# AdaLN linear attention with a top-2 mixture-of-experts feed-forward layer

A Trainium2 kernel in Tile, and a series of changes to it. Each change is traced through the code, then its result is given.

For each of two batches, `phase_a` walks eight blocks of 512 tokens: VectorE takes the layer statistics, TensorE transposes and projects, ScalarE modulates, and the key-value state is summed into `acc`. `phase_b` then computes queries, attention and the output projection, adds the projection into the resident `xt`, stores that to `out`, writes the second norm to `h2_d`, and `route` scatters token numbers and weights into `map_d`. After both batches a table of 39 expert blocks is built; for each, `fetch` gathers tokens and weights, `gate` computes the gated activations, and `linear_out` adds the result into `out` by indirect DMA. Tiles come from pools in which one tag owns a fixed number of slots, and the framework derives all semaphores from the reads and writes of each tile.

## The inputs

The reference program's inputs, by name, type and shape:

~~~text
L0_attn_x: float32 [2, 4096, 512]
L0_attn_w_qkv: float32 [1536, 512]
L0_attn_w_proj: float32 [512, 512]
L0_attn_b_proj: float32 [512]
L0_ffn_router_logits: float32 [512, 8]
L0_ffn_gating_einsum: float32 [8, 2, 512, 512]
L0_ffn_linear: float32 [8, 512, 512]
L0_ffn_per_expert_scale: float32 [8]
L0_ffn_router_scale: float32 [512]
L0_c: float32 [2, 512]
L0_wmod: float32 [512, 3072]
~~~

## The kernel

This version passes the check below.

~~~python
from contextlib import ExitStack
import concourse.bass as bass
import concourse.tile as tile
from concourse import mybir
from concourse.bass import IndirectOffsetOnAxis
from concourse.masks import make_identity
from concourse._compat import with_exitstack
FP = mybir.dt.float32
I32 = mybir.dt.int32
AF = mybir.ActivationFunctionType
ALU = mybir.AluOpType
AX = mybir.AxisListType
PSUM = bass.MemoryType.PSUM
DRAM = bass.MemoryType.DRAM
P = 128
B, N, C = 2, 4096, 512
HEADS, HD = 16, 32
E, TOPK, H = 8, 2, 512
KC = C // P
HC = H // P
TB = 512
NT = TB // P
NTOK = B * N
NBLK = N // TB
GH = P // HD
CAP = NTOK
NEB = (NTOK * TOPK) // TB + E - 1
LN_EPS = 1e-5
RMS_EPS = 1e-6
DEN_EPS = 1e-15
MASKED = -3.0e38
@with_exitstack
def adaln_linear_attention_moe_kernel(
    ctx: ExitStack,
    tc: tile.TileContext,
    x: bass.AP,
    wqkv: bass.AP,
    wproj: bass.AP,
    bproj: bass.AP,
    rlog: bass.AP,
    wgate: bass.AP,
    wlin: bass.AP,
    pes: bass.AP,
    rscale: bass.AP,
    cond: bass.AP,
    wmod: bass.AP,
    out: bass.AP,
):
    nc = tc.nc
    const = ctx.enter_context(tc.tile_pool(name="const", bufs=1))
    dram = ctx.enter_context(tc.tile_pool(name="dram", bufs=1, space=DRAM))
    h2_d = dram.tile([NTOK + TB, C], FP, tag="h2d", name="h2_d")
    map_d = dram.tile([E * CAP + TB, 2], FP, tag="mapd", name="map_d")
    ident = const.tile([P, P], FP, tag="ident", name="ident")
    make_identity(nc, ident)
    ones = const.tile([P, P], FP, tag="ones", name="ones")
    nc.gpsimd.memset(ones, 1.0)
    upper = const.tile([P, P], FP, tag="upper", name="upper")
    nc.gpsimd.affine_select(
        out=upper, in_=ones, compare_op=ALU.is_gt, fill=0.0, base=0,
        pattern=[[1, P]], channel_multiplier=-1,
    )
    head_mask = const.tile([P, GH], FP, tag="hmask", name="head_mask")
    nc.gpsimd.affine_select(
        out=head_mask, in_=ones[:, 0:GH], compare_op=ALU.is_ge, fill=0.0, base=0,
        pattern=[[-HD, GH]], channel_multiplier=1,
    )
    nc.gpsimd.affine_select(
        out=head_mask, in_=head_mask, compare_op=ALU.is_ge, fill=0.0, base=HD - 1,
        pattern=[[HD, GH]], channel_multiplier=-1,
    )
    eps_ln = const.tile([P, 1], FP, tag="epsln", name="eps_ln")
    nc.gpsimd.memset(eps_ln, LN_EPS)
    eps_rms = const.tile([P, 1], FP, tag="epsrms", name="eps_rms")
    nc.gpsimd.memset(eps_rms, RMS_EPS)
    def iota(shape, pattern, mult, tag, pool=const):
        ti = pool.tile(shape, I32, tag=tag + "i", name=tag + "_i")
        nc.gpsimd.iota(ti, pattern=pattern, base=0, channel_multiplier=mult)
        tf = pool.tile(shape, FP, tag=tag, name=tag)
        nc.vector.tensor_copy(tf, ti)
        return tf
    iota_e = iota([P, E], [[1, E]], 0, "iota_e")
    iota_e8 = const.tile([P, E], FP, tag="iota_e8", name="iota_e8")
    nc.vector.tensor_scalar(iota_e8, iota_e, float(E), None, ALU.add)
    iota_tok = iota([P, TOPK, NT], [[0, TOPK], [1, NT]], NT, "iota_tok")
    with tc.tile_pool(name="pad", bufs=1) as padp:
        padi = padp.tile([P, TB], I32, tag="padi", name="padi")
        nc.gpsimd.iota(padi, pattern=[[1, TB]], base=NTOK, channel_multiplier=0)
        padm = padp.tile([P, TB, 2], FP, tag="padm", name="padm")
        nc.gpsimd.memset(padm, 0.0)
        nc.vector.tensor_copy(padm[:, :, 0], padi)
        zeros = padp.tile([P, NT * C], FP, tag="zeros", name="zeros")
        nc.vector.memset(zeros, 0.0)
        nc.sync.dma_start(
            out=map_d[0 : P * TB, :].rearrange("(p j) s -> p (j s)", j=TB),
            in_=padm.rearrange("p j s -> p (j s)"),
        )
        nc.sync.dma_start(
            out=map_d[E * CAP : E * CAP + TB, :].rearrange("(o j) s -> o (j s)", o=1),
            in_=padm[0:1].rearrange("p j s -> p (j s)"),
        )
        for dst in (h2_d, out):
            nc.sync.dma_start(
                out=dst[NTOK : NTOK + TB, :].rearrange("(p t) c -> p (t c)", t=NT),
                in_=zeros,
            )
    cum = const.tile([P, E], FP, tag="cum", name="cum")
    nc.vector.memset(cum, 0.0)
    gb = const.tile([P, B, C], FP, tag="gb", name="gb")
    with ExitStack() as st:
        wp = st.enter_context(tc.tile_pool(name="w", bufs=1))
        xp = st.enter_context(tc.tile_pool(name="xp", bufs=1))
        wk = st.enter_context(tc.tile_pool(name="wk", bufs=2))
        sm = st.enter_context(tc.tile_pool(name="sm", bufs=2))
        ps_t = st.enter_context(tc.tile_pool(name="ps_t", bufs=2, space=PSUM))
        ps_m = st.enter_context(tc.tile_pool(name="ps_m", bufs=5, space=PSUM))
        ps_s = st.enter_context(tc.tile_pool(name="ps_s", bufs=1, space=PSUM))
        def big(name):
            return wk.tile([P, KC, TB], FP, tag="big", name=name, bufs=4)
        def bank(name):
            return ps_m.tile([P, 512], FP, tag="mm", name=name)
        xblk = {}
        def load_x(b, i):
            r0 = b * N + i * TB
            xt = xp.tile([P, NT, C], FP, tag="x", name=f"x_{b}_{i}", bufs=NBLK)
            nc.sync.dma_start(
                out=xt, in_=x[r0 : r0 + TB, :].rearrange("(p t) c -> p t c", t=NT)
            )
            xblk[(b, i)] = xt
        cnd = wp.tile([P, KC, B], FP, tag="cnd", name="cnd")
        nc.sync.dma_start(out=cnd, in_=cond)
        load_x(0, 0)
        def load_mod(m):
            wm = big(f"wm_{m}")
            nc.sync.dma_start(
                out=wm,
                in_=wmod[:, m * C : (m + 1) * C].rearrange("(k p) n -> p k n", p=P),
            )
            return wm
        wm_sa = load_mod(0)
        wm_ca = load_mod(1)
        wqkv_sb = wp.tile([P, KC, 3 * C], FP, tag="wqkv", name="wqkv_sb")
        nc.sync.dma_start(out=wqkv_sb, in_=wqkv.rearrange("(k p) n -> p k n", p=P))
        load_x(0, 1)
        pes_sb = wp.tile([P, E], FP, tag="pes", name="pes_sb")
        nc.sync.dma_start(out=pes_sb, in_=pes.partition_broadcast(P))
        bproj_sb = wp.tile([P, C], FP, tag="bproj", name="bproj_sb")
        nc.sync.dma_start(out=bproj_sb, in_=bproj.partition_broadcast(P))
        rl = wp.tile([P, KC, E], FP, tag="rl", name="rl")
        nc.sync.dma_start(out=rl, in_=rlog)
        rs = wp.tile([P, KC], FP, tag="rs", name="rs")
        nc.sync.dma_start(out=rs, in_=rscale)
        nc.vector.tensor_scalar(rs, rs, float(C) ** -0.5, None, ALU.mult)
        for k in range(KC):
            nc.vector.tensor_scalar(rl[:, k, :], rl[:, k, :], rs[:, k : k + 1], None, ALU.mult)
        silu = wp.tile([P, KC, B], FP, tag="silu", name="silu")
        nc.scalar.activation(silu, cnd, AF.Silu)
        modc = wp.tile([P, 2, KC, B], FP, tag="modc", name="modc")
        pm = bank("pm_cols")
        for m, wm in ((0, wm_sa), (1, wm_ca)):
            for oc in range(KC):
                col = (m * KC + oc) * B
                for k in range(KC):
                    nc.tensor.matmul(
                        pm[:, col : col + B],
                        wm[:, k, oc * P : (oc + 1) * P],
                        silu[:, k, :],
                        start=(k == 0),
                        stop=(k == KC - 1),
                    )
        pmv = pm[:, 0 : 2 * KC * B].rearrange("p (m k b) -> p m k b", m=2, k=KC)
        nc.vector.tensor_copy(modc[:, 0], pmv[:, 0])
        nc.vector.tensor_scalar(modc[:, 1], pmv[:, 1], 1.0, None, ALU.add)
        ga = wp.tile([P, B, C], FP, tag="ga", name="ga")
        sb = wp.tile([P, B, C], FP, tag="sb", name="sb")
        cb1 = wp.tile([P, B, C], FP, tag="cb1", name="cb1")
        def clamp_gate(dst, src, name):
            mag = wk.tile([P, C], FP, tag="t512", name=f"mag_{name}", bufs=5)
            nc.scalar.activation(mag, src, AF.Abs)
            nc.vector.tensor_scalar(mag, mag, 0.25, None, ALU.max)
            sgn = wk.tile([P, C], FP, tag="t512", name=f"sgn_{name}", bufs=5)
            nc.vector.tensor_scalar(sgn, src, 0.0, 2.0, ALU.is_ge, ALU.mult)
            nc.vector.scalar_tensor_tensor(dst, sgn, -1.0, mag, ALU.add, ALU.mult)
        def modulation_rows():
            silu_b = []
            for b in range(B):
                sl = wk.tile([P, KC, P], FP, tag="t512", name=f"silu_b{b}", bufs=5)
                silu_b.append(sl)
                for k in range(KC):
                    nc.vector.tensor_scalar(
                        sl[:, k, :], ones, silu[:, k, b : b + 1], None, ALU.mult
                    )
            for m in range(2, 6):
                wm = load_mod(m)
                for b in range(B):
                    pr = bank(f"pm_{m}_{b}")
                    for k in range(KC):
                        nc.tensor.matmul(
                            pr, silu_b[b][:, k, :], wm[:, k, :],
                            start=(k == 0), stop=(k == KC - 1),
                        )
                    if m == 2:
                        clamp_gate(ga[:, b], pr, f"a{b}")
                    elif m == 3:
                        nc.scalar.copy(sb[:, b], pr)
                    elif m == 4:
                        nc.scalar.add(cb1[:, b], pr, 1.0)
                    else:
                        clamp_gate(gb[:, b], pr, f"b{b}")
        stats = {}
        def layer_stats(src, name):
            s6 = sm.tile([P, NT, nc.vector.BN_STATS_DIM], FP, tag="bn6", name=f"bn6_{name}")
            mv = sm.tile([P, NT, 2], FP, tag="mv", name=f"mv_{name}", bufs=NBLK + 2)
            for t in range(NT):
                nc.vector.bn_stats(s6[:, t, :], src[:, t, :])
                nc.vector.bn_aggr(mv[:, t, :], s6[:, t, :])
            nc.scalar.activation(mv[:, :, 1], mv[:, :, 1], AF.Sqrt, bias=eps_ln)
            nc.vector.reciprocal(mv[:, :, 1], mv[:, :, 1])
            return mv
        def normed_transposed(b, i, part):
            xt, mv = xblk[(b, i)], stats[(b, i)]
            xh = []
            for t in range(NT):
                h = wk.tile([P, C], FP, tag="t512", name=f"xh{part}_{b}_{i}_{t}", bufs=5)
                nc.vector.tensor_scalar(
                    h, xt[:, t, :], mv[:, t, 0:1], mv[:, t, 1:2], ALU.subtract, ALU.mult
                )
                xh.append(h)
            hT = big(f"hT{part}_{b}_{i}")
            for k in range(KC):
                pt = ps_t.tile([P, 512], FP, tag="tr", name=f"pt{part}_{b}_{i}_{k}")
                for t in range(NT):
                    nc.tensor.transpose(
                        pt[:, t * P : (t + 1) * P], xh[t][:, k * P : (k + 1) * P], ident
                    )
                nc.scalar.activation(
                    hT[:, k, :], pt, AF.Identity,
                    bias=modc[:, 0, k, b : b + 1], scale=modc[:, 1, k, b : b + 1],
                )
            return hT
        VW = P + 1
        def phase_a(b, i, acc):
            stats[(b, i)] = layer_stats(xblk[(b, i)], f"a_{b}_{i}")
            hT = normed_transposed(b, i, "a")
            ks, vs = [], []
            for t in range(NT):
                pk = bank(f"pk_{b}_{i}_{t}")
                pv = bank(f"pv_{b}_{i}_{t}")
                for dst, c0 in ((pk, C), (pv, 2 * C)):
                    for k in range(KC):
                        nc.tensor.matmul(
                            dst, hT[:, k, t * P : (t + 1) * P], wqkv_sb[:, k, c0 : c0 + C],
                            start=(k == 0), stop=(k == KC - 1),
                        )
                kt = wk.tile([P, C], FP, tag="k", name=f"k_{b}_{i}_{t}", bufs=5)
                nc.scalar.activation(kt, pk, AF.Relu)
                vt = wk.tile([P, KC, VW], FP, tag="v", name=f"v_{b}_{i}_{t}", bufs=5)
                nc.gpsimd.memset(vt[:, :, P:VW], 1.0)
                nc.vector.tensor_copy(vt[:, :, 0:P], pv.rearrange("p (g e) -> p g e", g=KC))
                ks.append(kt)
                vs.append(vt)
            for half in range(2):
                pa = bank(f"pa_{b}_{i}_{half}")
                for j in range(2):
                    g = 2 * half + j
                    for t in range(NT):
                        nc.tensor.matmul(
                            pa[:, j * VW : (j + 1) * VW],
                            ks[t][:, g * P : (g + 1) * P],
                            vs[t][:, g, :],
                            start=(t == 0),
                            stop=(t == NT - 1),
                        )
                dst = acc[:, 2 * half : 2 * half + 2, :]
                src = pa[:, 0 : 2 * VW].rearrange("p (j e) -> p j e", j=2)
                if i == 0:
                    nc.vector.tensor_copy(dst, src)
                else:
                    nc.vector.tensor_tensor(dst, src, dst, ALU.add)
        NW = P + GH
        def head_state(b, acc):
            kv = wp.tile([P, KC, NW], FP, tag="kv", name=f"kv_{b}", bufs=2)
            for g in range(KC):
                nc.vector.tensor_tensor(
                    kv[:, g, 0:P].rearrange("p (h e) -> p h e", h=GH),
                    acc[:, g, 0:P].rearrange("p (h e) -> p h e", h=GH),
                    head_mask.unsqueeze(2).to_broadcast([P, GH, HD]),
                    ALU.mult,
                )
                nc.vector.tensor_scalar(
                    kv[:, g, P:NW], head_mask, acc[:, g, P:VW], None, ALU.mult
                )
            return kv
        def phase_b(b, i, kv, wo, bg):
            xt = xblk[(b, i)]
            blk = b * NBLK + i
            r0 = blk * TB
            hT = normed_transposed(b, i, "b")
            qT = big(f"qT_{b}_{i}")
            for g in range(KC):
                pq = bank(f"pq_{b}_{i}_{g}")
                for k in range(KC):
                    nc.tensor.matmul(
                        pq, wqkv_sb[:, k, g * P : (g + 1) * P], hT[:, k, :],
                        start=(k == 0), stop=(k == KC - 1),
                    )
                nc.scalar.activation(qT[:, g, :], pq, AF.Relu)
            for t in range(NT):
                nc.gpsimd.tensor_tensor(xt[:, t, :], xt[:, t, :], bg, ALU.add)
            for t in range(NT):
                halves = []
                den = sm.tile([P, KC, GH], FP, tag="den", name=f"den_{b}_{i}_{t}")
                for half in range(2):
                    pn = bank(f"pn_{b}_{i}_{t}_{half}")
                    for j in range(2):
                        g = 2 * half + j
                        nc.tensor.matmul(
                            pn[:, j * NW : (j + 1) * NW],
                            qT[:, g, t * P : (t + 1) * P],
                            kv[:, g, :],
                            start=True,
                            stop=True,
                        )
                    pv = pn[:, 0 : 2 * NW].rearrange("p (j e) -> p j e", j=2)
                    nc.vector.tensor_scalar(
                        den[:, 2 * half : 2 * half + 2, :], pv[:, :, P:NW], DEN_EPS, None, ALU.add
                    )
                    halves.append(pv)
                nc.vector.reciprocal(den, den)
                at = wk.tile([P, C], FP, tag="at", name=f"at_{b}_{i}_{t}")
                for half in range(2):
                    nc.vector.tensor_tensor(
                        at[:, half * 2 * P : (half + 1) * 2 * P].rearrange(
                            "p (j h e) -> p j h e", j=2, h=GH
                        ),
                        halves[half][:, :, 0:P].rearrange("p j (h e) -> p j h e", h=GH),
                        den[:, 2 * half : 2 * half + 2, :].unsqueeze(3).to_broadcast([P, 2, GH, HD]),
                        ALU.mult,
                    )
                pt = ps_t.tile([P, 512], FP, tag="tr", name=f"pat_{b}_{i}_{t}")
                for g in range(KC):
                    nc.tensor.transpose(
                        pt[:, g * P : (g + 1) * P], at[:, g * P : (g + 1) * P], ident
                    )
                atT = wk.tile([P, C], FP, tag="tT", name=f"atT_{b}_{i}_{t}", bufs=3)
                nc.scalar.copy(atT, pt)
                po = bank(f"po_{b}_{i}_{t}")
                for g in range(KC):
                    nc.tensor.matmul(
                        po, atT[:, g * P : (g + 1) * P], wo[:, g, :],
                        start=(g == 0), stop=(g == KC - 1),
                    )
                nc.vector.tensor_tensor(xt[:, t, :], po, xt[:, t, :], ALU.add)
            nc.sync.dma_start(
                out=out[r0 : r0 + TB, :].rearrange("(p t) c -> p t c", t=NT), in_=xt
            )
            mv = layer_stats(xt, f"b_{b}_{i}")
            h2 = big(f"h2_{b}_{i}")
            ssq = sm.tile([P, NT], FP, tag="ssq", name=f"ssq_{b}_{i}")
            plg = ps_s.tile([P, 512], FP, tag="sm", name=f"plg_{b}_{i}")
            for t in range(NT):
                nc.vector.scalar_tensor_tensor(
                    h2[:, t, :], xt[:, t, :], mv[:, t, 0:1], cb1[:, b], ALU.subtract, ALU.mult
                )
                nc.vector.scalar_tensor_tensor(
                    h2[:, t, :], h2[:, t, :], mv[:, t, 1:2], sb[:, b], ALU.mult, ALU.add
                )
                sq = wk.tile([P, C], FP, tag="at", name=f"sq_{b}_{i}_{t}")
                nc.scalar.activation(sq, h2[:, t, :], AF.Square, accum_out=ssq[:, t : t + 1])
                pt = ps_t.tile([P, 512], FP, tag="tr", name=f"ph_{b}_{i}_{t}")
                for k in range(KC):
                    nc.tensor.transpose(
                        pt[:, k * P : (k + 1) * P], h2[:, t, k * P : (k + 1) * P], ident
                    )
                h2T = wk.tile([P, C], FP, tag="tT", name=f"h2T_{b}_{i}_{t}", bufs=3)
                nc.scalar.copy(h2T, pt)
                for k in range(KC):
                    nc.tensor.matmul(
                        plg[:, t * E : (t + 1) * E], h2T[:, k * P : (k + 1) * P], rl[:, k, :],
                        start=(k == 0), stop=(k == KC - 1),
                    )
            nc.sync.dma_start(
                out=h2_d[r0 : r0 + TB, :].rearrange("(p t) c -> p t c", t=NT), in_=h2
            )
            route(blk, plg, ssq)
        def route(blk, plg, ssq):
            def tl(shape, tag):
                return sm.tile(shape, FP, tag=tag, name=f"{tag}_{blk}")
            def over_e(a):
                return a.unsqueeze(2).to_broadcast([P, NT, E])
            def over_t(a):
                return a.unsqueeze(1).to_broadcast([P, NT, E])
            rr = tl([P, NT], "rr")
            nc.scalar.activation(rr, ssq, AF.Sqrt, bias=eps_rms, scale=1.0 / C)
            nc.vector.reciprocal(rr, rr)
            d = tl([P, NT, E], "d")
            lgv = plg[:, 0 : NT * E].rearrange("p (t e) -> p t e", t=NT)
            nc.vector.tensor_tensor(d, lgv, over_e(rr), ALU.mult)
            m = tl([P, NT], "m")
            nc.vector.tensor_reduce(m, d, AX.X, ALU.max)
            nc.vector.tensor_tensor(d, d, over_e(m), ALU.subtract)
            pr = tl([P, NT, E], "pr")
            nc.scalar.activation(pr, d, AF.Exp)
            s = tl([P, NT], "s")
            nc.vector.tensor_reduce(s, pr, AX.X, ALU.add)
            nc.vector.reciprocal(s, s)
            nc.vector.tensor_tensor(pr, pr, over_e(s), ALU.mult)
            idx = tl([P, TOPK, NT], "idx")
            oh = tl([P, TOPK, NT, E], "oh")
            eq = tl([P, NT, E], "eq")
            cand = tl([P, NT, E], "cand")
            nc.vector.tensor_scalar(eq, d, 0.0, None, ALU.is_ge)
            for k in range(TOPK):
                if k:
                    nc.vector.scalar_tensor_tensor(d, oh[:, 0], MASKED, d, ALU.mult, ALU.add)
                    m2 = tl([P, NT], "m2")
                    nc.vector.tensor_reduce(m2, d, AX.X, ALU.max)
                    nc.vector.tensor_tensor(eq, d, over_e(m2), ALU.is_equal)
                nc.vector.scalar_tensor_tensor(
                    cand, eq, -float(E), over_t(iota_e8), ALU.mult, ALU.add
                )
                nc.vector.tensor_reduce(idx[:, k], cand, AX.X, ALU.min)
                nc.vector.tensor_tensor(oh[:, k], over_t(iota_e), over_e(idx[:, k]), ALU.is_equal)
            both = tl([P, NT, E], "both")
            nc.vector.tensor_tensor(both, oh[:, 0], oh[:, 1], ALU.add)
            pre = tl([P, NT, E], "pre")
            nc.vector.tensor_copy(pre[:, 0], cum)
            for t in range(1, NT):
                nc.vector.tensor_tensor(pre[:, t], pre[:, t - 1], both[:, t - 1], ALU.add)
            nc.vector.tensor_tensor(cum, pre[:, NT - 1], both[:, NT - 1], ALU.add)
            prk = ps_s.tile([P, 512], FP, tag="sm", name=f"prk_{blk}")
            nc.tensor.matmul(
                prk[:, 0 : NT * E], upper, both.rearrange("p t e -> p (t e)"),
                start=True, stop=False,
            )
            nc.tensor.matmul(
                prk[:, 0 : NT * E], ones, pre.rearrange("p t e -> p (t e)"),
                start=False, stop=True,
            )
            def chosen(src, tag):
                prod = sm.tile([P, TOPK, NT * E], FP, tag="prod", name=f"prod_{tag}_{blk}")
                nc.vector.tensor_tensor(
                    prod, src, oh.rearrange("p k t e -> p k (t e)"), ALU.mult
                )
                got = tl([P, TOPK, NT], tag)
                nc.vector.tensor_reduce(
                    got, prod.rearrange("p k (t e) -> p k t e", t=NT), AX.X, ALU.add
                )
                return got
            def over_k(a):
                return a.unsqueeze(1).to_broadcast([P, TOPK, NT * E])
            rank = chosen(over_k(prk[:, 0 : NT * E]), "rank")
            slot = sm.tile([P, TOPK, NT], I32, tag="slot", name=f"slot_{blk}", bufs=3)
            nc.vector.scalar_tensor_tensor(slot, idx, float(CAP), rank, ALU.mult, ALU.add)
            pk = chosen(over_k(pr.rearrange("p t e -> p (t e)")), "pk")
            ren = tl([P, NT], "ren")
            nc.vector.tensor_tensor(ren, pk[:, 0], pk[:, 1], ALU.add)
            bad = tl([P, NT], "bad")
            nc.vector.tensor_scalar(bad, ren, 0.0, None, ALU.is_le)
            nc.vector.tensor_tensor(ren, ren, bad, ALU.max)
            nc.vector.reciprocal(ren, ren)
            prod = sm.tile([P, TOPK * NT, E], FP, tag="prod", name=f"prod_sc_{blk}")
            nc.vector.tensor_tensor(
                prod,
                oh.rearrange("p k t e -> p (k t) e"),
                pes_sb.unsqueeze(1).to_broadcast([P, TOPK * NT, E]),
                ALU.mult,
            )
            sc = tl([P, TOPK, NT], "sc")
            nc.vector.tensor_reduce(sc.rearrange("p k t -> p (k t)"), prod, AX.X, ALU.add)
            nc.vector.tensor_tensor(
                pk, pk, ren.unsqueeze(1).to_broadcast([P, TOPK, NT]), ALU.mult
            )
            pair = sm.tile([P, TOPK, NT, 2], FP, tag="pair", name=f"pair_{blk}", bufs=3)
            nc.vector.tensor_tensor(pair[:, :, :, 1], pk, sc, ALU.mult)
            nc.vector.tensor_scalar(
                pair[:, :, :, 0], iota_tok, float(blk * TB), None, ALU.add
            )
            for k in range(TOPK):
                for t in range(NT):
                    nc.gpsimd.indirect_dma_start(
                        out=map_d,
                        out_offset=IndirectOffsetOnAxis(ap=slot[:, k, t : t + 1], axis=0),
                        in_=pair[:, k, t, :],
                        in_offset=None,
                    )
        for b in range(B):
            acc = wp.tile([P, KC, VW], FP, tag="acc", name=f"acc_{b}", bufs=2)
            for i in range(NBLK):
                if (b, i) not in xblk:
                    load_x(b, i)
                phase_a(b, i, acc)
                if b == 0 and i == 1:
                    modulation_rows()
            wo = wp.tile([P, KC, C], FP, tag="wo", name=f"wo_{b}")
            nc.sync.dma_start(out=wo, in_=wproj.rearrange("(k p) n -> p k n", p=P))
            for g in range(KC):
                nc.vector.tensor_tensor(wo[:, g, :], wo[:, g, :], ga[:, b], ALU.mult)
            bg = wp.tile([P, C], FP, tag="bg", name=f"bg_{b}")
            nc.vector.tensor_tensor(bg, bproj_sb, ga[:, b], ALU.mult)
            kv = head_state(b, acc)
            for i in range(NBLK):
                phase_b(b, i, kv, wo, bg)
        ptot = ps_s.tile([P, 512], FP, tag="sm", name="ptot")
        nc.tensor.matmul(ptot[:, 0:E], ones, cum, start=True, stop=True)
        tot = const.tile([P, E], FP, tag="tot", name="tot")
        nc.vector.tensor_copy(tot, ptot[:, 0:E])
    mt = ctx.enter_context(tc.tile_pool(name="mt", bufs=1))
    gw = ctx.enter_context(tc.tile_pool(name="gw", bufs=2))
    ew = ctx.enter_context(tc.tile_pool(name="ew", bufs=2))
    pe_t = ctx.enter_context(tc.tile_pool(name="pe_t", bufs=2, space=PSUM))
    pe_g = ctx.enter_context(tc.tile_pool(name="pe_g", bufs=4, space=PSUM))
    pe_y = ctx.enter_context(tc.tile_pool(name="pe_y", bufs=2, space=PSUM))
    MB = CAP // TB
    iota_mb = iota([P, MB], [[TB, MB]], 0, "iota_mb", mt)
    iota_j = iota([P, NEB], [[1, NEB]], 0, "iota_j", mt)
    iota_p = iota([P, 1], [[0, 1]], 1, "iota_p", mt)
    tri = iota([P, E, E], [[1, E], [-1, E]], 0, "tri", mt)
    nc.vector.tensor_scalar(tri, tri, 0.0, None, ALU.is_ge)
    def meta(shape, tag, dt=FP):
        return mt.tile(shape, dt, tag=tag, name=tag)
    need = meta([P, E, MB], "need")
    nc.vector.tensor_tensor(
        need,
        iota_mb.unsqueeze(1).to_broadcast([P, E, MB]),
        tot.unsqueeze(2).to_broadcast([P, E, MB]),
        ALU.is_lt,
    )
    nb = meta([P, E], "nb")
    nc.vector.tensor_reduce(nb, need, AX.X, ALU.add)
    upto = meta([P, E, E], "upto")
    nc.vector.tensor_tensor(upto, tri, nb.unsqueeze(1).to_broadcast([P, E, E]), ALU.mult)
    ends = meta([P, E], "ends")
    nc.vector.tensor_reduce(ends, upto, AX.X, ALU.add)
    ends_j = ends.unsqueeze(1).to_broadcast([P, NEB, E])
    past = meta([P, NEB, E], "past")
    nc.vector.tensor_tensor(
        past, ends_j, iota_j.unsqueeze(2).to_broadcast([P, NEB, E]), ALU.is_le
    )
    ej = meta([P, NEB], "ej")
    nc.vector.tensor_reduce(ej, past, AX.X, ALU.add)
    nc.vector.tensor_tensor(past, past, ends_j, ALU.mult)
    lj = meta([P, NEB], "lj")
    nc.vector.tensor_reduce(lj, past, AX.X, ALU.max)
    nc.vector.tensor_tensor(lj, iota_j, lj, ALU.subtract)
    used = meta([P, NEB], "used")
    nc.vector.tensor_scalar(used, ej, E - 0.5, None, ALU.is_lt)
    nc.vector.tensor_tensor(lj, lj, used, ALU.mult)
    nc.vector.scalar_tensor_tensor(lj, ej, float(MB), lj, ALU.mult, ALU.add)
    mrow = meta([P, NEB], "mrow", I32)
    nc.vector.tensor_scalar(mrow, lj, float(P), iota_p, ALU.mult, ALU.add)
    nc.vector.tensor_scalar(ej, ej, float(E - 1), None, ALU.min)
    wrow = meta([P, NEB], "wrow", I32)
    nc.vector.tensor_scalar(wrow, ej, float(P), iota_p, ALU.mult, ALU.add)
    map_rows = map_d.rearrange("(r t) s -> r (t s)", t=NT)
    def gather(dst, src, ids):
        nc.gpsimd.indirect_dma_start(
            out=dst, out_offset=None, in_=src, in_offset=IndirectOffsetOnAxis(ap=ids, axis=0)
        )
    state = {}
    def fetch(j):
        mp = ew.tile([P, NT, 2], FP, tag="mp", name=f"mp_{j}", bufs=4)
        gather(mp.rearrange("p t s -> p (t s)"), map_rows, mrow[:, j : j + 1])
        ids = ew.tile([P, NT], I32, tag="ids", name=f"ids_{j}", bufs=4)
        nc.vector.tensor_copy(ids, mp[:, :, 0])
        sel = ew.tile([P, B, NT], FP, tag="sel", name=f"sel_{j}", bufs=4)
        nc.vector.tensor_scalar(sel[:, 0], mp[:, :, 0], float(N), None, ALU.is_lt)
        nc.vector.tensor_scalar(sel[:, 1], mp[:, :, 0], float(N), None, ALU.is_ge)
        xg = ew.tile([P, NT, C], FP, tag="xg", name=f"xg_{j}")
        for t in range(NT):
            gather(xg[:, t, :], h2_d, ids[:, t : t + 1])
        wg = gw.tile([P, KC, 2 * H], FP, tag="wg", name=f"wg_{j}")
        gather(wg.rearrange("p k n -> p (k n)"), wgate, wrow[:, j : j + 1])
        wl = gw.tile([P, HC, C], FP, tag="wl", name=f"wl_{j}", bufs=3)
        gather(wl.rearrange("p k n -> p (k n)"), wlin, wrow[:, j : j + 1])
        state[j] = (mp, ids, sel, xg, wg, wl)
    acts = {}
    def gate(j):
        _, _, _, xg, wg, _ = state[j]
        xT = ew.tile([P, KC, TB], FP, tag="xT", name=f"xT_{j}")
        for k in range(KC):
            pt = pe_t.tile([P, 512], FP, tag="tr", name=f"px_{j}_{k}")
            for t in range(NT):
                nc.tensor.transpose(
                    pt[:, t * P : (t + 1) * P], xg[:, t, k * P : (k + 1) * P], ident
                )
            if k % 2:
                nc.scalar.copy(xT[:, k, :], pt)
            else:
                nc.vector.tensor_copy(xT[:, k, :], pt)
        aT = ew.tile([P, HC, TB], FP, tag="aT", name=f"aT_{j}")
        for hc in range(HC):
            pg = []
            for u in range(2):
                p = pe_g.tile([P, TB], FP, tag="g", name=f"pg_{j}_{hc}_{u}")
                c0 = u * H + hc * P
                for k in range(KC):
                    nc.tensor.matmul(
                        p, wg[:, k, c0 : c0 + P], xT[:, k, :],
                        start=(k == 0), stop=(k == KC - 1),
                    )
                pg.append(p)
            ge = ew.tile([P, TB], FP, tag="ge", name=f"ge_{j}_{hc}")
            nc.scalar.activation(ge, pg[0], AF.Gelu_apprx_tanh)
            nc.vector.tensor_tensor(aT[:, hc, :], pg[1], ge, ALU.mult)
        acts[j] = aT
    def linear_out(j):
        mp, ids, sel, _, _, wl = state.pop(j)
        aT = acts.pop(j)
        for t in range(NT):
            py = pe_y.tile([P, C], FP, tag="y", name=f"py_{j}_{t}")
            for hc in range(HC):
                nc.tensor.matmul(
                    py, aT[:, hc, t * P : (t + 1) * P], wl[:, hc, :],
                    start=(hc == 0), stop=(hc == HC - 1),
                )
            g = ew.tile([P, C], FP, tag="gsel", name=f"gsel_{j}_{t}")
            nc.scalar.activation(g, gb[:, 0], AF.Copy, scale=sel[:, 0, t : t + 1])
            nc.vector.scalar_tensor_tensor(
                g, gb[:, 1], sel[:, 1, t : t + 1], g, ALU.mult, ALU.add
            )
            y = ew.tile([P, C], FP, tag="y", name=f"y_{j}_{t}", bufs=5)
            nc.vector.scalar_tensor_tensor(y, py, mp[:, t, 1:2], g, ALU.mult, ALU.mult)
            nc.gpsimd.indirect_dma_start(
                out=out,
                out_offset=IndirectOffsetOnAxis(ap=ids[:, t : t + 1], axis=0),
                in_=y,
                in_offset=None,
                compute_op=ALU.add,
            )
    fetch(0)
    fetch(1)
    gate(0)
    for j in range(NEB):
        if j + 1 < NEB:
            gate(j + 1)
        if j + 2 < NEB:
            fetch(j + 2)
        linear_out(j)
def kernel(**inputs):
    import numpy as np
    import concourse.bacc as bacc
    from concourse.bass_utils import run_bass_kernel_spmd
    a = {n: np.asarray(v) for n, v in inputs.items()}
    by_chunk = lambda w, n: w.reshape(n, P, -1).transpose(1, 0, 2)
    gate_w = a["L0_ffn_gating_einsum"].transpose(0, 3, 1, 2).reshape(E, KC, P, 2 * H)
    lin_w = a["L0_ffn_linear"].reshape(E, HC, P, C)
    laid = {
        "x": a["L0_attn_x"].reshape(NTOK, C),
        "wqkv": a["L0_attn_w_qkv"].T,
        "wproj": a["L0_attn_w_proj"].T,
        "bproj": a["L0_attn_b_proj"].reshape(1, C),
        "rlog": by_chunk(a["L0_ffn_router_logits"], KC),
        "wgate": gate_w.transpose(0, 2, 1, 3).reshape(E * P, KC * 2 * H),
        "wlin": lin_w.transpose(0, 2, 1, 3).reshape(E * P, HC * C),
        "pes": a["L0_ffn_per_expert_scale"].reshape(1, E),
        "rscale": a["L0_ffn_router_scale"].reshape(KC, P).T,
        "cond": by_chunk(a["L0_c"].T, KC),
        "wmod": a["L0_wmod"],
    }
    nc = bacc.Bacc("TRN2", target_bir_lowering=False, num_devices=1)
    arrays, args = {}, []
    for name, v in laid.items():
        v = np.ascontiguousarray(v)
        arrays[f"in_{name}"] = v
        args.append(
            nc.dram_tensor(f"in_{name}", v.shape, mybir.dt.from_np(v.dtype), kind="ExternalInput").ap()
        )
    args.append(nc.dram_tensor("out_0", (NTOK + TB, C), FP, kind="ExternalOutput").ap())
    with tile.TileContext(nc) as tc:
        adaln_linear_attention_moe_kernel(tc, *args)
    r = run_bass_kernel_spmd(nc, [arrays], core_ids=[0])
    return np.asarray(r.results[0]["out_0"])[:NTOK].reshape(B, N, C)
~~~

## The check

Each version is built for the chip and then run in the instruction-level simulator with its race detector on. The run must end, and the outputs must be finite and agree with the reference within bounds. A version can fail by a data race (a PSUM bank conflict among them), a semaphore race, a deadlock, NaN or inf, wrong values, a read of memory that it has not written, or a refusal by the build. The simulator fills memory that was never written with NaN and refuses most reads of bytes that still belong to an earlier tile. Tile gives a tile its slot at its first write; tiles of one tag take their slots in the order in which the code first writes them, while other ready work may be reordered; a deadlock over slots is found when the kernel is built.

## Change 1, to the kernel above

~~~diff
--- before.py
+++ after.py
@@ -291,10 +291,9 @@
                     kv[:, g, P:NW], head_mask, acc[:, g, P:VW], None, ALU.mult
                 )
             return kv
-        def phase_b(b, i, kv, wo, bg):
+        qTs = {}
+        def queries(b, i, bg):
             xt = xblk[(b, i)]
-            blk = b * NBLK + i
-            r0 = blk * TB
             hT = normed_transposed(b, i, "b")
             qT = big(f"qT_{b}_{i}")
             for g in range(KC):
@@ -305,9 +304,14 @@
                         start=(k == 0), stop=(k == KC - 1),
                     )
                 nc.scalar.activation(qT[:, g, :], pq, AF.Relu)
+            qTs[(b, i)] = qT
             for t in range(NT):
                 nc.gpsimd.tensor_tensor(xt[:, t, :], xt[:, t, :], bg, ALU.add)
-            for t in range(NT):
+        def attend(b, i, kv, wo):
+            xt, qT = xblk[(b, i)], qTs.pop((b, i))
+            r0 = b * N + i * TB
+            ats = {}
+            def weigh(t):
                 halves = []
                 den = sm.tile([P, KC, GH], FP, tag="den", name=f"den_{b}_{i}_{t}")
                 for half in range(2):
@@ -327,7 +331,7 @@
                     )
                     halves.append(pv)
                 nc.vector.reciprocal(den, den)
-                at = wk.tile([P, C], FP, tag="at", name=f"at_{b}_{i}_{t}")
+                at = wk.tile([P, C], FP, tag="at", name=f"at_{b}_{i}_{t}", bufs=3)
                 for half in range(2):
                     nc.vector.tensor_tensor(
                         at[:, half * 2 * P : (half + 1) * 2 * P].rearrange(
@@ -337,6 +341,9 @@
                         den[:, 2 * half : 2 * half + 2, :].unsqueeze(3).to_broadcast([P, 2, GH, HD]),
                         ALU.mult,
                     )
+                ats[t] = at
+            def turn(t):
+                at = ats.pop(t)
                 pt = ps_t.tile([P, 512], FP, tag="tr", name=f"pat_{b}_{i}_{t}")
                 for g in range(KC):
                     nc.tensor.transpose(
@@ -344,6 +351,9 @@
                     )
                 atT = wk.tile([P, C], FP, tag="tT", name=f"atT_{b}_{i}_{t}", bufs=3)
                 nc.scalar.copy(atT, pt)
+                ats[t] = atT
+            def project(t):
+                atT = ats.pop(t)
                 po = bank(f"po_{b}_{i}_{t}")
                 for g in range(KC):
                     nc.tensor.matmul(
@@ -351,22 +361,36 @@
                         start=(g == 0), stop=(g == KC - 1),
                     )
                 nc.vector.tensor_tensor(xt[:, t, :], po, xt[:, t, :], ALU.add)
-            nc.sync.dma_start(
-                out=out[r0 : r0 + TB, :].rearrange("(p t) c -> p t c", t=NT), in_=xt
-            )
+            for step in range(NT + 2):
+                if step < NT:
+                    weigh(step)
+                if 1 <= step <= NT:
+                    turn(step - 1)
+                if step >= 2:
+                    project(step - 2)
+                if step == NT + 1:
+                    nc.sync.dma_start(
+                        out=out[r0 : r0 + TB, :].rearrange("(p t) c -> p t c", t=NT), in_=xt
+                    )
+                yield
+        def second_norm(b, i):
+            xt = xblk[(b, i)]
+            r0 = b * N + i * TB
             mv = layer_stats(xt, f"b_{b}_{i}")
             h2 = big(f"h2_{b}_{i}")
             ssq = sm.tile([P, NT], FP, tag="ssq", name=f"ssq_{b}_{i}")
             plg = ps_s.tile([P, 512], FP, tag="sm", name=f"plg_{b}_{i}")
-            for t in range(NT):
+            turned = {}
+            def norm(t):
                 nc.vector.scalar_tensor_tensor(
                     h2[:, t, :], xt[:, t, :], mv[:, t, 0:1], cb1[:, b], ALU.subtract, ALU.mult
                 )
                 nc.vector.scalar_tensor_tensor(
                     h2[:, t, :], h2[:, t, :], mv[:, t, 1:2], sb[:, b], ALU.mult, ALU.add
                 )
-                sq = wk.tile([P, C], FP, tag="at", name=f"sq_{b}_{i}_{t}")
+                sq = wk.tile([P, C], FP, tag="at", name=f"sq_{b}_{i}_{t}", bufs=3)
                 nc.scalar.activation(sq, h2[:, t, :], AF.Square, accum_out=ssq[:, t : t + 1])
+            def turn(t):
                 pt = ps_t.tile([P, 512], FP, tag="tr", name=f"ph_{b}_{i}_{t}")
                 for k in range(KC):
                     nc.tensor.transpose(
@@ -374,15 +398,39 @@
                     )
                 h2T = wk.tile([P, C], FP, tag="tT", name=f"h2T_{b}_{i}_{t}", bufs=3)
                 nc.scalar.copy(h2T, pt)
+                turned[t] = h2T
+            def logits(t):
+                h2T = turned.pop(t)
                 for k in range(KC):
                     nc.tensor.matmul(
                         plg[:, t * E : (t + 1) * E], h2T[:, k * P : (k + 1) * P], rl[:, k, :],
                         start=(k == 0), stop=(k == KC - 1),
                     )
-            nc.sync.dma_start(
-                out=h2_d[r0 : r0 + TB, :].rearrange("(p t) c -> p t c", t=NT), in_=h2
-            )
-            route(blk, plg, ssq)
+            for step in range(NT + 2):
+                if step < NT:
+                    norm(step)
+                if 1 <= step <= NT:
+                    turn(step - 1)
+                if step >= 2:
+                    logits(step - 2)
+                if step == NT:
+                    nc.sync.dma_start(
+                        out=h2_d[r0 : r0 + TB, :].rearrange("(p t) c -> p t c", t=NT), in_=h2
+                    )
+                if step == NT + 1:
+                    route(b * NBLK + i, plg, ssq)
+                yield
+        def phase_b(b, kv, wo, bg):
+            for i in range(NBLK + 1):
+                going = []
+                if i < NBLK:
+                    queries(b, i, bg)
+                    going.append(attend(b, i, kv, wo))
+                if i:
+                    going.append(second_norm(b, i - 1))
+                for _ in range(NT + 2):
+                    for g in going:
+                        next(g)
         def route(blk, plg, ssq):
             def tl(shape, tag):
                 return sm.tile(shape, FP, tag=tag, name=f"{tag}_{blk}")
@@ -499,8 +547,7 @@
             bg = wp.tile([P, C], FP, tag="bg", name=f"bg_{b}")
             nc.vector.tensor_tensor(bg, bproj_sb, ga[:, b], ALU.mult)
             kv = head_state(b, acc)
-            for i in range(NBLK):
-                phase_b(b, i, kv, wo, bg)
+            phase_b(b, kv, wo, bg)
         ptot = ps_s.tile([P, 512], FP, tag="sm", name="ptot")
         nc.tensor.matmul(ptot[:, 0:E], ones, cum, start=True, stop=True)
         tot = const.tile([P, E], FP, tag="tot", name="tot")
~~~

The change splits `phase_b` into `queries` and the generators `attend` and `second_norm`, and interleaves one block's attention with the previous block's second norm. Two things are to be checked: whether each tile of tags `at` and `tT` has its last read before a later tile needs its slot, and whether `second_norm` for each block reads `xt` only after every `project` of that block has written it.

In step s, `weigh` writes `at` number s, `turn` transposes `at` s−1 into `atT` s−1, and `project` reads `atT` s−2. Then `second_norm` writes `sq` s and `h2T` s−1, and `logits` reads `h2T` s−2. In iterations 1 to 7 tag `at` therefore alternates `at`, `sq`, with `bufs=3` in both requests. In tag `tT`, also three slots, `h2T` s−1 follows `atT` s−2, read by `project` just before, and `atT` s−1 follows `h2T` s−3, read by `logits` one step earlier. In iterations 0 and 8 one generator runs alone, and the tile three before had its last read at least one step earlier. Each release precedes the write that needs it.

`attend` yields six times and `for _ in range(NT + 2)` calls `next` six times, so all four `project` calls of block `i` fall in iteration `i`. `second_norm` for that block is created in iteration `i` + 1, and its `layer_stats(xt, f"b_{b}_{i}")` runs at its first `next`. `xt` is one tile, so the tracked dependency makes those reads wait for the four additions.

Verdict: it passes the check.

Result: the version passed the check.

## Change 2, on top of change 1

~~~diff
--- before.py
+++ after.py
@@ -388,9 +388,8 @@
                 nc.vector.scalar_tensor_tensor(
                     h2[:, t, :], h2[:, t, :], mv[:, t, 1:2], sb[:, b], ALU.mult, ALU.add
                 )
-                sq = wk.tile([P, C], FP, tag="at", name=f"sq_{b}_{i}_{t}", bufs=3)
+                sq = wk.tile([P, C], FP, tag="at", name=f"sq_{b}_{i}_{t}")
                 nc.scalar.activation(sq, h2[:, t, :], AF.Square, accum_out=ssq[:, t : t + 1])
-            def turn(t):
                 pt = ps_t.tile([P, 512], FP, tag="tr", name=f"ph_{b}_{i}_{t}")
                 for k in range(KC):
                     nc.tensor.transpose(
@@ -606,6 +605,10 @@
         )
     state = {}
     def fetch(j):
+        wg = gw.tile([P, KC, 2 * H], FP, tag="wg", name=f"wg_{j}")
+        gather(wg.rearrange("p k n -> p (k n)"), wgate, wrow[:, j : j + 1])
+        wl = gw.tile([P, HC, C], FP, tag="wl", name=f"wl_{j}", bufs=3)
+        gather(wl.rearrange("p k n -> p (k n)"), wlin, wrow[:, j : j + 1])
         mp = ew.tile([P, NT, 2], FP, tag="mp", name=f"mp_{j}", bufs=4)
         gather(mp.rearrange("p t s -> p (t s)"), map_rows, mrow[:, j : j + 1])
         ids = ew.tile([P, NT], I32, tag="ids", name=f"ids_{j}", bufs=4)
@@ -616,10 +619,6 @@
         xg = ew.tile([P, NT, C], FP, tag="xg", name=f"xg_{j}")
         for t in range(NT):
             gather(xg[:, t, :], h2_d, ids[:, t : t + 1])
-        wg = gw.tile([P, KC, 2 * H], FP, tag="wg", name=f"wg_{j}")
-        gather(wg.rearrange("p k n -> p (k n)"), wgate, wrow[:, j : j + 1])
-        wl = gw.tile([P, HC, C], FP, tag="wl", name=f"wl_{j}", bufs=3)
-        gather(wl.rearrange("p k n -> p (k n)"), wlin, wrow[:, j : j + 1])
         state[j] = (mp, ids, sel, xg, wg, wl)
     acts = {}
     def gate(j):
~~~

The change drops `bufs=3` from `sq`, folds the transposes of `second_norm` into `norm`, and moves the `wg` and `wl` gathers to the front of `fetch`. Two things are to be checked: whether every function that the step loop of `second_norm` calls is defined in a scope it can see, and whether `at` and `sq` can share tag `at` with the buffer counts that each requests.

The step loop of `second_norm` calls `norm`, `turn`, `logits` and `route`. With the line `def turn(t):` gone, the transposes and the copy into `h2T` become the tail of `norm`, and `second_norm` itself defines only `norm` and `logits`. The `turn` that remains is local to `attend`, a sibling function whose names `second_norm` cannot see. The call `turn(step - 1)`, first reached at step 1, has nothing to resolve to.

Tag `at` fails one step sooner. `weigh` requests `at` from `wk` with `bufs=3`. `sq` now names no `bufs` and takes the pool's default of 2, although one tag has one slot count. Iteration 0 of `phase_b` runs `attend` alone, and its four `at` tiles fix the count at 3. In iteration 1 the first `next(g)` advances `attend` for block 1, and the second enters `second_norm` for block 0. That runs step 0, calls `norm(0)`, and requests `sq` with 2. The build stops there, before step 1 and long before the moved gathers in `fetch` are traced.

Verdict: the build refuses it.

Result: the version was refused by the build.

~~~text
AssertionError: In a pool, same tags must have the same bufs, align_bytes and offset, but bufs 2 != 3 or align_bytes 32 != 32 or offset None != None for at
  line 549, in adaln_linear_attention_moe_kernel: phase_b(b, kv, wo, bg)
  line 432, in phase_b: next(g)
  line 410, in second_norm: norm(step)
  line 391, in norm: sq = wk.tile([P, C], FP, tag="at", name=f"sq_{b}_{i}_{t}")
~~~

## Change 3, to the kernel above

~~~diff
--- before.py
+++ after.py
@@ -73,10 +73,10 @@
     nc.gpsimd.memset(eps_ln, LN_EPS)
     eps_rms = const.tile([P, 1], FP, tag="epsrms", name="eps_rms")
     nc.gpsimd.memset(eps_rms, RMS_EPS)
-    def iota(shape, pattern, mult, tag, pool=const):
-        ti = pool.tile(shape, I32, tag=tag + "i", name=tag + "_i")
+    def iota(shape, pattern, mult, tag):
+        ti = const.tile(shape, I32, tag=tag + "i", name=tag + "_i")
         nc.gpsimd.iota(ti, pattern=pattern, base=0, channel_multiplier=mult)
-        tf = pool.tile(shape, FP, tag=tag, name=tag)
+        tf = const.tile(shape, FP, tag=tag, name=tag)
         nc.vector.tensor_copy(tf, ti)
         return tf
     iota_e = iota([P, E], [[1, E]], 0, "iota_e")
@@ -174,6 +174,7 @@
         ga = wp.tile([P, B, C], FP, tag="ga", name="ga")
         sb = wp.tile([P, B, C], FP, tag="sb", name="sb")
         cb1 = wp.tile([P, B, C], FP, tag="cb1", name="cb1")
+        silu_b = wp.tile([P, B, KC, P], FP, tag="silub", name="silu_b")
         def clamp_gate(dst, src, name):
             mag = wk.tile([P, C], FP, tag="t512", name=f"mag_{name}", bufs=5)
             nc.scalar.activation(mag, src, AF.Abs)
@@ -182,13 +183,10 @@
             nc.vector.tensor_scalar(sgn, src, 0.0, 2.0, ALU.is_ge, ALU.mult)
             nc.vector.scalar_tensor_tensor(dst, sgn, -1.0, mag, ALU.add, ALU.mult)
         def modulation_rows():
-            silu_b = []
             for b in range(B):
-                sl = wk.tile([P, KC, P], FP, tag="t512", name=f"silu_b{b}", bufs=5)
-                silu_b.append(sl)
                 for k in range(KC):
                     nc.vector.tensor_scalar(
-                        sl[:, k, :], ones, silu[:, k, b : b + 1], None, ALU.mult
+                        silu_b[:, b, k, :], ones, silu[:, k, b : b + 1], None, ALU.mult
                     )
             for m in range(2, 6):
                 wm = load_mod(m)
@@ -196,7 +194,7 @@
                     pr = bank(f"pm_{m}_{b}")
                     for k in range(KC):
                         nc.tensor.matmul(
-                            pr, silu_b[b][:, k, :], wm[:, k, :],
+                            pr, silu_b[:, b, k, :], wm[:, k, :],
                             start=(k == 0), stop=(k == KC - 1),
                         )
                     if m == 2:
@@ -505,20 +503,19 @@
         nc.tensor.matmul(ptot[:, 0:E], ones, cum, start=True, stop=True)
         tot = const.tile([P, E], FP, tag="tot", name="tot")
         nc.vector.tensor_copy(tot, ptot[:, 0:E])
-    mt = ctx.enter_context(tc.tile_pool(name="mt", bufs=1))
     gw = ctx.enter_context(tc.tile_pool(name="gw", bufs=2))
     ew = ctx.enter_context(tc.tile_pool(name="ew", bufs=2))
     pe_t = ctx.enter_context(tc.tile_pool(name="pe_t", bufs=2, space=PSUM))
     pe_g = ctx.enter_context(tc.tile_pool(name="pe_g", bufs=4, space=PSUM))
     pe_y = ctx.enter_context(tc.tile_pool(name="pe_y", bufs=2, space=PSUM))
     MB = CAP // TB
-    iota_mb = iota([P, MB], [[TB, MB]], 0, "iota_mb", mt)
-    iota_j = iota([P, NEB], [[1, NEB]], 0, "iota_j", mt)
-    iota_p = iota([P, 1], [[0, 1]], 1, "iota_p", mt)
-    tri = iota([P, E, E], [[1, E], [-1, E]], 0, "tri", mt)
+    iota_mb = iota([P, MB], [[TB, MB]], 0, "iota_mb")
+    iota_j = iota([P, NEB], [[1, NEB]], 0, "iota_j")
+    iota_p = iota([P, 1], [[0, 1]], 1, "iota_p")
+    tri = iota([P, E, E], [[1, E], [-1, E]], 0, "tri")
     nc.vector.tensor_scalar(tri, tri, 0.0, None, ALU.is_ge)
     def meta(shape, tag, dt=FP):
-        return mt.tile(shape, dt, tag=tag, name=tag)
+        return const.tile(shape, dt, tag=tag, name=tag)
     need = meta([P, E, MB], "need")
     nc.vector.tensor_tensor(
         need,
~~~

The change makes `silu_b` a single tile in `wp`, removes the pool `mt`, and allocates the late `iota` and `meta` tiles in `const`. Two things are to be checked: whether `const`, `wp`, `xp`, `wk` and `sm` together fit in a partition of SBUF, and whether every slice of `silu_b` is written before the matmuls into `pr` read it.

`const` is entered on `ctx` and stays open to the end, so all its slots lie beside the pools of the first phase. With slots padded to 32 bytes, its early tiles take 5,952 bytes of a partition, 4,096 of them `gb`. The late tiles add 3,904: `MB` is 16 and `NEB` is 39, so `past` alone is 1,248 and `need` 512. `wp` takes 57,856 plus 4,096 for `silu_b`, `xp` eight slots of 8,192, and `wk` 73,888. The sum is 9,856 + 61,952 + 65,536 + 73,888 = 211,232.

The Trainium skill's page "SBUF — State Buffer" gives about 208 KiB usable, about 212,800 bytes, so about 1,600 are left for `sm`. Its double-buffered tags `oh` and `prod` take 512 each, and `d`, `pr`, `eq`, `cand`, `both` and `pre` 256 each: 2,560 already. `sm` cannot be placed.

The order on `silu_b` is sound: the first loop of `modulation_rows` writes all eight slices `silu_b[:, b, k, :]` before the loop over `m` issues a matmul that reads one. The build ends at the pool regardless.

Verdict: the build refuses it.

Result: the version was refused by the build.

~~~text
ValueError: Not enough space for pool "sm" with 4.09375 kb per partition, max_allocated=0 in MemoryType.SB. There was 1.5625 kb per partition left
  Pool allocated at kernel.py:114
  line 668, in kernel: adaln_linear_attention_moe_kernel(tc, *args)
~~~

## Change 4, to the kernel above

~~~diff
--- before.py
+++ after.py
@@ -174,6 +174,7 @@
         ga = wp.tile([P, B, C], FP, tag="ga", name="ga")
         sb = wp.tile([P, B, C], FP, tag="sb", name="sb")
         cb1 = wp.tile([P, B, C], FP, tag="cb1", name="cb1")
+        silu_b = wp.tile([P, B, KC, P], FP, tag="silub", name="silu_b")
         def clamp_gate(dst, src, name):
             mag = wk.tile([P, C], FP, tag="t512", name=f"mag_{name}", bufs=5)
             nc.scalar.activation(mag, src, AF.Abs)
@@ -182,13 +183,10 @@
             nc.vector.tensor_scalar(sgn, src, 0.0, 2.0, ALU.is_ge, ALU.mult)
             nc.vector.scalar_tensor_tensor(dst, sgn, -1.0, mag, ALU.add, ALU.mult)
         def modulation_rows():
-            silu_b = []
             for b in range(B):
-                sl = wk.tile([P, KC, P], FP, tag="t512", name=f"silu_b{b}", bufs=5)
-                silu_b.append(sl)
                 for k in range(KC):
                     nc.vector.tensor_scalar(
-                        sl[:, k, :], ones, silu[:, k, b : b + 1], None, ALU.mult
+                        silu_b[:, b, k, :], ones, silu[:, k, b : b + 1], None, ALU.mult
                     )
             for m in range(2, 6):
                 wm = load_mod(m)
@@ -196,7 +194,7 @@
                     pr = bank(f"pm_{m}_{b}")
                     for k in range(KC):
                         nc.tensor.matmul(
-                            pr, silu_b[b][:, k, :], wm[:, k, :],
+                            pr, silu_b[:, b, k, :], wm[:, k, :],
                             start=(k == 0), stop=(k == KC - 1),
                         )
                     if m == 2:
~~~

The change replaces the two `silu_b` tiles of tag `t512` in `wk` with one tile in `wp` that holds both batches. Two things are to be checked: whether the tiles of `clamp_gate` and `normed_transposed` still take and release the five `t512` slots in a workable order, and whether `wp` with `silu_b` fits in SBUF beside `const`, `xp`, `wk` and `sm`.

`clamp_gate` requests `mag` and `sgn`, and its last line reads both into `dst`, so one call holds two `t512` slots. It runs four times, for `m` 2 and 5 over two batches. `normed_transposed` holds four `h` tiles until the transposes at `k` = 3 have read them. Four fit in five slots. The tag's requests follow the code: four of `phase_a(0, 1)`, eight of `modulation_rows`, four of block 2. A tile that waits for a slot waits for transposes or `dst` writes that stand earlier, and these need no later `t512` tile. `silu_b` itself holds no slot of the tag.

With slots padded to 32 bytes, `const` takes 5,952 bytes of a partition, `wp` 57,856 plus 4,096 for `silu_b`, `xp` 65,536 and `wk` 73,888, together 207,328. `sm` takes 4,192, counting six values per row in `bn6`, for 211,520. The Trainium skill's page "SBUF — State Buffer" gives about 208 KiB usable, 212,992 bytes, so all five pools fit. The late tiles stay in `mt`, which opens only after the `with ExitStack() as st:` block has closed these pools except `const`.

Verdict: it passes the check.

Result: the version passed the check.
